# A change to a kernel

A Trainium2 kernel in raw Bass. Each change is traced through the code before it is run; then its result is given, and at the end why.

## The inputs

The reference program's inputs, by name, type and shape:

~~~text
L0_attn_x: float32 [8, 512, 128]
L0_attn_W_rvk: float32 [384, 128]
L0_attn_W_out: float32 [128, 128]
L0_attn_time_decay: float32 [128]
L0_attn_time_first: float32 [128]
L0_ffn_Win: float32 [128, 64]
L0_ffn_bin_: float32 [64]
L0_ffn_W1: float32 [64, 16]
L0_ffn_b1: float32 [64, 16]
L0_ffn_W2: float32 [64, 16]
L0_ffn_b2: float32 [64]
L0_ffn_Wout: float32 [64, 128]
L0_ffn_bout: float32 [128]
L0_c: float32 [8, 128]
L0_wmod: float32 [128, 768]
L1_attn_W_Q: float32 [128, 128]
L1_attn_W_K: float32 [128, 128]
L1_attn_W_V: float32 [128, 128]
L1_attn_W_O: float32 [128, 128]
L1_ffn_w_g: float32 [8, 128]
L1_ffn_c_fc: float32 [8, 128, 512]
L1_ffn_c_proj: float32 [8, 512, 128]
L1_c: float32 [8, 128]
L1_wmod: float32 [128, 768]
L2_attn_W_in: float32 [128, 128]
L2_attn_b_in: float32 [128]
L2_attn_W_qkva: float32 [2048, 128]
L2_attn_b_qkva: float32 [2048]
L2_attn_W_y: float32 [128, 512]
L2_attn_b_y: float32 [128]
L2_attn_W_out: float32 [128, 128]
L2_attn_b_out: float32 [128]
L2_attn_h0_re: float32 [8, 32, 32]
L2_attn_h0_im: float32 [8, 32, 32]
L2_ffn_gate_w: float32 [2, 128]
L2_ffn_w1: float32 [2, 128, 512]
L2_ffn_b1: float32 [2, 512]
L2_ffn_w2: float32 [2, 512, 128]
L2_ffn_b2: float32 [2, 128]
L2_ffn_sw1: float32 [128, 512]
L2_ffn_sb1: float32 [512]
L2_ffn_sw2: float32 [512, 128]
L2_ffn_sb2: float32 [128]
L2_c: float32 [8, 128]
L2_wmod: float32 [128, 768]
L3_attn_Wq: float32 [128, 1024]
L3_attn_Wk: float32 [128, 1024]
L3_attn_Wv: float32 [128, 256]
L3_attn_Wa: float32 [128, 8]
L3_attn_Wb: float32 [128, 8]
L3_attn_Wg: float32 [128, 256]
L3_attn_Wo: float32 [256, 128]
L3_attn_A_log: float32 [8]
L3_attn_dt_bias: float32 [8]
L3_attn_conv_q: float32 [1024, 4]
L3_attn_conv_k: float32 [1024, 4]
L3_attn_conv_v: float32 [256, 4]
L3_attn_o_norm_w: float32 [32]
L3_ffn_W_r: float32 [128, 128]
L3_ffn_W_k: float32 [128, 128]
L3_ffn_W_v: float32 [128, 128]
L3_ffn_mu_r: float32 [128]
L3_ffn_mu_k: float32 [128]
L3_c: float32 [8, 128]
L3_wmod: float32 [128, 768]
~~~

## The kernel

This version passes the check below. Parts that the changes do not touch are left out, as marked.

~~~python
from contextlib import ExitStack
import numpy as np
import concourse.bass as bass
from concourse import mybir
F32 = mybir.dt.float32
U32 = mybir.dt.uint32
ALU = mybir.AluOpType
ACT = mybir.ActivationFunctionType
AX = mybir.AxisListType
C = 128
B = 8
T = 512
# ... lines 13 to 15 left out
LEAST = -37.0
SA, CA, GA, SB_, CB, GB = range(6)
class Steps:
    def __init__(self, steps, stage, counts, unit=1):
        self.steps, self.stage, self.counts, self.unit, self.n = steps, stage, counts, unit, 0
    def did(self, name=None):
        self.n += self.unit
        if name is not None:
            self.counts[self.stage, self.steps.name, name] = self.n
        return self.unit
    def at(self, name):
        return self.counts.get((self.stage, self.steps.name, name), 1)
class Kernel:
    def __init__(self, nc, counts):
        self.nc, self.counts, self.stack, self.w = nc, counts, ExitStack(), {}
        self.ps = self.stack.enter_context(nc.psum_tensor("ps", [128, 8, 512], F32))
        names = ("tensor_steps", "scalar_steps", "vector_steps", "gpsimd_steps", "dma_steps")
        self.sems = [self.stack.enter_context(nc.semaphore(n)) for n in names]
    def sb(self, name, shape, dt=F32, stack=None):
        return (stack or self.stack).enter_context(self.nc.sbuf_tensor(name, shape, dt))
    def stage(self, name):
        pe, act, dve, pool, dma = (Steps(s, name, self.counts, u) for s, u in zip(self.sems, (1, 1, 1, 1, 16)))
        return pe, act, dve, pool, dma
    def end(self):
        with self.nc.Block() as block:
            @block.vector
            def _(v):
                for s in self.sems:
                    v.sem_clear(s)
class Norm:
    def __init__(self, k, st, tag, bank_c, bank_v, x, h, mod, shift, scale, tmp):
        self.k, self.st, self.tag, self.x, self.h, self.tmp = k, st, tag, x, h, tmp
        self.pc, self.pv = k.ps[:, bank_c, :], k.ps[:, bank_v, :]
        self.shift, self.scale = mod[:, shift:shift + 1], mod[:, scale:scale + 1]
    def tensor(self, e):
        pe, act, dve, pool, _ = self.st
# ... lines 52 to 56 left out
        pe, act, dve, pool, _ = self.st
# ... lines 58 to 64 left out
    def vector(self, e):
        pe, act, dve, pool, _ = self.st
        g = self.tag
        e.wait_ge(act.steps, act.at(g + "rs"))
        e.tensor_tensor(self.tmp[:, 1, :], self.pc, self.tmp[:, 2, :], ALU.mult).then_inc(dve.steps, dve.did())
        e.wait_ge(dve.steps, dve.n)
        e.tensor_scalar(self.h, self.tmp[:, 1, :], self.scale, self.shift, ALU.mult, ALU.add).then_inc(dve.steps, dve.did(g + "h"))
def ts(i, n):
    return slice(i * n, (i + 1) * n)
# ... lines 74 to 89 left out
    pe, act, dve, pool, dma = k.stage("load_" + group)
    with k.nc.Block() as block:
        @block.sync
        def _(e):
            for name in GROUPS[group]:
                e.dma_start(k.w[name][:], a[name]).then_inc(dma.steps, dma.did("all"))
            e.wait_ge(dma.steps, dma.at("all"))
# ... lines 97 to 100 left out
    k.X = k.sb("X", [C, B, T])
    k.eps = k.sb("eps", [C, 1])
    k.mod = k.sb("mod", [C, 4, 6, B])
    k.modb = k.sb("modb", [C, 4, 6])
    st = pe, act, dve, pool, dma = k.stage("load")
# ... lines 106 to 110 left out
        def _(e):
            for name, ap in a.items():
                if name in GROUPS["all"] + GROUPS["modulation"]:
                    e.dma_start(k.w[name][:], ap).then_inc(dma.steps, dma.did())
            e.dma_start(k.X[:], a["x"]).then_inc(dma.steps, dma.did("all"))
            e.wait_ge(dma.steps, dma.at("all"))
        @block.scalar
        def _(e):
            e.wait_ge(dma.steps, dma.at("all"))
            e.activation(cT[:], k.w["cT"][:], ACT.Exp, scale=-1.0).then_inc(act.steps, act.did("exp"))
# ... lines 121 to 148 left out
        def _(e):
            e.wait_ge(dve.steps, dve.at("silu"))
            for l in range(4):
                for s in range(6):
                    i = (l * 6 + s) * B
                    ins = e.matmul(k.ps[:, 0, i:i + B], k.w["wmod"][:, l, ts(s, C)], cT[:, l, :], start=True, stop=True)
            ins.then_inc(pe.steps, pe.did("mod"))
# ... lines 156 to 162 left out
    pe, act, dve, pool, dma = k.stage("wkv_prologue")
    with nc.Block() as block:
        @block.scalar
        def _(e):
            e.activation(k.w_decay[:], k.w["decay"][:], ACT.Exp).then_inc(act.steps, act.did("exp"))
        @block.tensor
        def _(e):
            e.matmul(k.ps[:, 0, 0:1], k.w["Wout0"][0:64, :], k.w["b2_0"][0:64, :], start=True, stop=True).then_inc(pe.steps, pe.did("const"))
# ... lines 171 to 186 left out
        xb, h, ks, er, e1, e2, f1, f2, pm, n1, d1, y = (lanes(name, [C, T]) for name in (
            "xb", "h", "k", "er", "e1", "e2", "f1", "f2", "pm", "n1", "d1", "y"))
        pp, aa, bb = (lanes(name, [C, T + 1]) for name in ("pp", "aa", "bb"))
        tmp, modb = lanes("tmp", [C, 3, T]), lanes("modb", [C, 4, 6])
        e2v, n2 = ([tmp[l][:, i, :] for l in range(2)] for i in range(2))
        hid = k.sb("l0_hid", [C, 8, T], stack=s)
        bank = lambda l, i: k.ps[:, 4 * l + i, :]
# ... lines 194 to 354 left out
def flat(ap):
    return ap.rearrange("p a t -> p (a t)")
# ... lines 357 to 361 left out
        pe, act, dve, pool, dma = k.stage("choose")
        with k.nc.Block() as block:
            @block.tensor
            def _(e):
                for b in range(B):
                    ins = e.matmul(k.ps[0:16, 0, 0:16], qbar[:, b, :], kbar[:, b, :], start=(b == 0), stop=(b == B - 1))
                ins.then_inc(pe.steps, pe.did("score"))
# ... lines 369 to 377 left out
            def _(e):
                e.wait_ge(dve.steps, dve.at("idx"))
                e.dma_start(idx_row[0:1, :].rearrange("a (t s) -> a t s", s=3), idx[:, 0:3]).then_inc(dma.steps, dma.did("row"))
                e.wait_ge(dma.steps, dma.at("row"))
        k.end()
def block_attention(k, q1, k1, v1, idx_row):
    nc = k.nc
    NK, BLOCKS = 96, 4
# ... lines 386 to 396 left out
        scored = k.ps[:, 0:4, 0:4 * NK].rearrange("p g (n k) -> p g n k", k=NK)
# ... lines 398 to 535 left out
        ob, xb, h, tmp, modb = lanes("ob", [C, T]), lanes("xb", [C, T]), lanes("h", [C, T]), lanes("tmp", [C, 3, T]), lanes("modb", [C, 4, 6])
        bank = lambda l, i: k.ps[:, 2 * l + i, :]
# ... lines 538 to 557 left out
                def _(e):
                    for l in range(LANES):
                        e.tensor_copy(ob[l][:], flat(o1[:, batch(l), :])).then_inc(pool.steps, pool.did(f"ob{l}"))
                    for l in range(LANES):
                        e.wait_ge(dve.steps, dve.at(f"n{l}h"))
                        e.tensor_copy(flat(h1[:, batch(l), :]), h[l][:]).then_inc(pool.steps, pool.did())
                @block.scalar
                def _(e):
                    e.preload_act_table_set(EXP_LN)
                    for l in range(LANES):
                        n[l].scalar(e)
                        e.activation(flat(k.X[:, batch(l), :]), xb[l][:], ACT.Copy).then_inc(act.steps, act.did())
# ... lines 570 to 584 left out
def route(k, lg, gate_rows):
    E, NT = 8, B * T // C
    CAP = int(1.25 * B * T * 2 / E)
    nc = k.nc
    with ExitStack() as s:
# ... lines 590 to 600 left out
        rows = k.sb("rt_rows", [C, 2, C], stack=s)
        wide = lambda ap: ap.unsqueeze(2).to_broadcast([C, NT, E])
        pe, act, dve, pool, dma = k.stage("route")
        with nc.Block() as block:
# ... lines 605 to 644 left out
                e.tensor_copy(rows[:].rearrange("p a t -> p (a t)"), k.ps[:, 2, 0:2 * C]).then_inc(dve.steps, dve.did("rows"))
# ... lines 646 to 667 left out
            def _(e):
                e.wait_ge(dve.steps, dve.at("rows"))
                for i in range(2):
# ... lines 671 to 680 stand in the diff
        r = k.sb("ex_r", [C, 2, F, T], stack=s)
        hidden = lambda f: k.ps[:, f, :]
        total = lambda b: k.ps[:, 4 + b % 2, :]
        pe, act, dve, pool, dma = k.stage("experts")
# ... lines 685 to 696 stand in the diff
                    b, x = n // E, n % E
                    if x == 0:
                        e.wait_ge(dma.steps, dma.at(f"root{b}"))
# ... lines 700 to 703 left out
                for n in range(N):
                    if n + 1 < N:
                        scaled(n + 1)
                    for f in range(2):
# ... lines 708 to 715 stand in the diff
            def _(e):
                for n in range(N):
# ... lines 718 to 726 left out
            def _(e):
# ... lines 728 to 733 left out
                def down(n):
# ... lines 735 to 737 left out
                    for f in range(F):
                        if f < 2:
                            e.wait_ge(dve.steps, dve.at(f"r{n}{f}"))
                        else:
# ... lines 742 to 780 stand in the diff
        u, xb, h, rs = (sb(name, [C, T]) for name in ("u", "xb", "h", "rs"))
# ... lines 782 to 788 stand in the diff
        unit = sb("unit_qh", [C, 3, T])
# ... lines 790 to 795 left out
        F = [sb("F0", [C, T]), sb("F1", [C, T // 2]), sb("F2", [C, T // 2])]
        E = [sb("E0", [C, T]), sb("E1", [C, T // 2]), sb("E2", [C, T // 2])]
        F3, E3 = sb("F3", [C, 2, T]), sb("E3_lg", [C, 2, T])
        V = sb("V", [C, 4, 8, 96])
        KT = sb("KT", [C, 2, 4, C])
# ... lines 801 to 803 left out
        P = [k.ps[:, i, :] for i in range(8)]
# ... lines 805 to 809 left out
        def later(ap, n):
            return (ap, ap.rearrange("p r (c x) -> p r c x", c=2)[:, :, :, 8:16], ap[:, :, 16:32])[n]
# ... lines 812 to 816 left out
        def half_of(ap, i, later_half):
            if i == 0:
# ... lines 819 to 840 stand in the diff
                        if what == "center":
                            e.tensor_copy(xb[:], flat(k.X[:, bass.ds(mb, 1), :])).then_inc(pool.steps, pool.did("xb"))
# ... lines 843 to 863 left out
                def _(e):
                    def keys(_):
                        for r in range(2):
                            for i in range(4):
# ... lines 868 to 877 stand in the diff
                                e.wait_ge(pe.steps, pe.n)
                            for part, j, n_ in ((part, j, n_) for part in range(2) for j in range(4) for n_ in range(3)):
                                h4 = (turn_ + n_ // 2) % 4
# ... lines 881 to 894 stand in the diff
                            if j:
                                ins.then_inc(pe.steps, pe.did())
# ... lines 897 to 903 stand in the diff
                    def outputs(i):
# ... lines 905 to 910 left out
                        for turn_ in range(4):
                            for part, second, bank in ((part, second, bank) for part in range(2) for second in range(2) for bank in range(2)):
                                j, h4 = (turn_ + bank) % 4, 2 * bank + second
                                rows, t = ts(j, 32), slice(i * C + 32 * j, i * C + 32 * j + 32)
# ... lines 915 to 919 left out
                        for j, part, h4 in ((j, part, h4) for j in range(4) for part in range(2) for h4 in (0, 2, 1, 3)):
                            t = slice(i * C + 32 * j, i * C + 32 * j + 32)
                            ins = e.matmul(P[4 + h4 // 2][ts(h4 % 2, 64), t], H(4 * i + j, sg)[ts(h4, 32), (slice(32, 96), slice(0, 64))[part]],
                                           qs(sg)[ts(h4, 32), part, t], start=False, stop=(part == 1),
                                           tile_position=(32 * h4, 64 * (h4 % 2)), skip_group_check=True)
                        ins.then_inc(pe.steps, pe.did(f"y{i}"))
                    def turn(what):
                        if what == "values":
                            if sg is not None:
                                e.wait_ge(act.steps, act.at("kt1"))
                            for x in range(4):
                                e.matmul(P[6 + x // 2][:, ts(x % 2, 256)], u[:, ts(x, C)], k.w["W_v2"][:, ts(tg, 256)],
                                         start=True, stop=True).then_inc(pe.steps, pe.did(f"v{x // 2}"))
                    def make(what):
                        if what == "center":
                            e.wait_ge(pool.steps, pool.at("xb"))
                            if tg is not None:
                                e.wait_ge(dve.steps, dve.at("v0"))
                            e.matmul(P[6], k.w["center"][:], xb[:], start=True, stop=True).then_inc(pe.steps, pe.did("center"))
                        elif what == "spread":
                            e.wait_ge(act.steps, act.at("square"))
                            if tg is not None:
                                e.wait_ge(dve.steps, dve.at("v1"))
                            e.matmul(P[7], k.w["mean"][:], tmp[:, 0, :], start=True, stop=True).then_inc(pe.steps, pe.did("spread"))
# ... lines 944 to 955 stand in the diff
                                    e.wait_ge(act.steps, act.at("normed"))
                                e.matmul(P[6 + x % 2], k.w["W_qka"][:, j, ri, mg, :], u[:], start=True, stop=True).then_inc(pe.steps, pe.did(f"p{x}"))
                    def out(what):
# ... lines 959 to 966 left out
                            ins.then_inc(pe.steps, pe.did("yz"))
# ... lines 968 to 974 stand in the diff
                        for pair in range(2):
                            e.activation(y[:, copy_g, pair], P[4 + pair], ACT.Copy).then_inc(act.steps, act.did(f"copy{pair}"))
                    def keys(_):
# ... lines 978 to 985 left out
                    def make(what):
# ... lines 987 to 989 left out
                        elif what == "spread":
# ... lines 991 to 993 left out
                            e.activation(tmp[:, 2, :], tmp[:, 1, :], ACT.Exp, scale=-0.5).then_inc(act.steps, act.did("normed"))
                        elif what == "gate":
                            a = tmp[:, 0, :]
# ... lines 997 to 1004 stand in the diff
                                    if mg == 0 and ri == 0:
                                        e.wait_ge(dve.steps, dve.at("u"))
                                    e.activation((mag, spare)[ri], P[6 + x % 2], ACT.Square, bias=bias).then_inc(act.steps, act.did(f"square{ri}"))
# ... lines 1008 to 1041 left out
                    def out(what):
                        if what == "gate":
                            e.wait_ge(dve.steps, dve.at("yz"))
                            inverse_of_one_plus_exp(gate2[:])
                            e.activation(gate2[:], gate2[:], ACT.Exp, scale=-1.0).then_inc(act.steps, act.did("yz"))
# ... lines 1047 to 1054 stand in the diff
                        e.wait_ge(pe.steps, pe.at(f"s{i}"))
                        if i >= 2:
                            e.wait_ge(pe.steps, pe.at(f"y{i - 2}"))
                        whole = lambda ap: ap.rearrange("p (a x) -> p a x", a=8)
# ... lines 1059 to 1079 stand in the diff
                        if what == "center":
                            e.tensor_copy(k.modb[:], k.mod[:, :, :, bass.ds(mb, 1)].rearrange("p l s a -> p l (s a)")).then_inc(dve.steps, dve.did("modb"))
# ... lines 1082 to 1085 left out
                            e.tensor_scalar(h[:], tmp[:, 1, :], m[:, CA:CA + 1], m[:, SA:SA + 1], ALU.mult, ALU.add).then_inc(dve.steps, dve.did("normed"))
# ... lines 1087 to 1091 left out
                        elif what == "gated":
                            e.wait_ge(act.steps, act.at("z"))
                            e.tensor_tensor(u[:], u[:], tmp[:, 0, :], ALU.mult).then_inc(dve.steps, dve.did("u"))
# ... lines 1095 to 1100 stand in the diff
                        if what == "decays":
                            for plane in (R, I):
                                e.tensor_tensor(unit[:, plane], raw[:, tg, 2, plane - 1], rs[:], ALU.mult).then_inc(dve.steps, dve.did("unit"))
# ... lines 1104 to 1190 left out
                    def out(what):
# ... lines 1192 to 1198 left out
                        elif what == "gated":
                            e.wait_ge(act.steps, act.at("yz"))
                            e.tensor_tensor(h2[:], h2[:], gate2[:], ALU.mult).then_inc(dve.steps, dve.did("gated"))
                        elif what == "last":
# ... lines 1203 to 1209 stand in the diff
            @block.vector
            def _(e):
# ... lines 1212 to 1214 left out
                    e.memset(t[:], 0.0).then_inc(dve.steps, dve.did())
# ... lines 1216 to 1231 stand in the diff
        lanes = lambda name, shape: [k.sb(f"m_{name}{l}", shape, stack=s) for l in range(2)]
        xb, h, tmp, masked, modb = (lanes(name, shape) for name, shape in
# ... lines 1234 to 1236 left out
        gate = k.sb("m_gate", [C, C], stack=s)
        bias = k.sb("m_bias", [C, 1], stack=s)
        P = [k.ps[:, i, :] for i in range(8)]
        pe, act, dve, pool, dma = k.stage("mlp2_start")
        with nc.Block() as block:
            @block.vector
            def _(e):
                e.tensor_tensor(dw[:], k.w["gate_w2"][:, 1:2], k.w["gate_w2"][:, 0:1], ALU.subtract).then_inc(dve.steps, dve.did())
                e.tensor_reduce(bias[:], k.w["b2_2"][:], AX.X, ALU.add).then_inc(dve.steps, dve.did())
                e.wait_ge(dve.steps, dve.n)
                e.tensor_copy(gate[:], dw[:, 0:1].to_broadcast([C, C])).then_inc(dve.steps, dve.did())
# ... lines 1248 to 1258 left out
                def _(e):
                    for l in range(2):
                        e.tensor_copy(xb[l][:], flat(k.X[:, batch(l), :])).then_inc(pool.steps, pool.did(f"xb{l}"))
                @block.tensor
                def _(e):
                    def down(i):
                        l, p_, f = order[i]
                        e.wait_ge(act.steps, act.at(f"r{i}"))
                        e.matmul(total(l), k.w["w2_2"][:, p_, f, :], r[:, i % 4, :], start=(i % 12 == 0), stop=(i % 12 == 11)).then_inc(pe.steps, pe.did(f"d{i}"))
# ... lines 1268 to 1312 left out
def delta_rule(k):
    nc = k.nc
    TAPS, NH, NT = 4, 8, 4
    with ExitStack() as s:
# ... lines 1317 to 1319 left out
        xb = k.sb("d_xb", [C, T], stack=s)
        hp = k.sb("d_hp", [C, T + 3], stack=s)
        QK = k.sb("d_QK", [C, 2, NH, T], stack=s)
        KT = k.sb("d_KT", [C, NT, NH, C], stack=s)
        VG = k.sb("d_values_gates", [C, 2, NT, 256], stack=s)
        V, G = VG[:, 0], VG[:, 1]
# ... lines 1326 to 1331 left out
        D = k.sb("d_D", [C, 2, 4, C], stack=s)
# ... lines 1333 to 1335 left out
        F, X, W = (k.sb("d_" + n, [C, 2, 4, 32], stack=s) for n in ("F", "X", "W"))
        rv, zz, ze, o1 = (k.sb("d_" + n, [C, 2, 4, 32], stack=s) for n in ("r", "zz", "ze", "o1"))
        P = [k.ps[:, i, :] for i in range(8)]
        m = k.modb[:, 3, :]
        pe, act, dve, pool, dma = k.stage("delta_start")
        with nc.Block() as block:
            @block.scalar
            def _(e):
                e.activation(neg_a[:], k.w["A_log"][:], ACT.Exp).then_inc(act.steps, act.did("a"))
            @block.vector
            def _(e):
                e.memset(hp[:, 0:3], 0.0).then_inc(dve.steps, dve.did())
                for j in range(TAPS):
                    e.tensor_tensor(w_v[:, j], k.w["Wv3"][:], k.w["conv_v"][:, j], ALU.mult).then_inc(dve.steps, dve.did())
                e.wait_ge(act.steps, act.at("a"))
                e.tensor_scalar(neg_a[:], neg_a[:], -1.0, None, ALU.mult).then_inc(dve.steps, dve.did())
# ... lines 1352 to 1357 left out
                def _(e):
                    src = k.dram["conv_qk"][n].rearrange("(a j) f -> a j f", a=1)
                    e.dma_start(taps, src.to_broadcast([C, TAPS, 8 * C])).then_inc(dma.steps, dma.did("taps"))
                @block.vector
                def _(e):
                    e.wait_ge(dma.steps, dma.at("taps"))
                    for j in range(TAPS):
                        e.tensor_tensor(w_qk[:, j, n], k.w["Wqk3"][:, n], taps[:, j], ALU.mult).then_inc(dve.steps, dve.did())
# ... lines 1366 to 1667 left out
                                e.tensor_tensor(ze[:, u], zz[:, u], wide("end", i, u, 32), ALU.mult).then_inc(dve.steps, dve.did(f"z{n}"))
# ... lines 1669 to 1701 left out
                            e.tensor_tensor(four("end"), four("gtot"), four("gc"), ALU.subtract).then_inc(dve.steps, dve.did("p_gc"))
# ... lines 1703 to 1743 left out
                def _(e):
                    e.wait_ge(pe.steps, pe.at("oT1"))
                    e.activation(OT[:, 1], P[1], ACT.Copy).then_inc(act.steps, act.did("oT"))
# ... lines 1747 to 1766 left out
def channel_mix(k):
    nc = k.nc
    with ExitStack() as s:
        lanes = lambda name, shape: [k.sb(f"c_{name}{l}", shape, stack=s) for l in range(2)]
        xb, dl, xr, xk, kk, rr = (lanes(n, [C, T]) for n in ("xb", "dl", "xr", "xk", "kk", "rr"))
        hp, tmp, modb = lanes("hp", [C, T + 1]), lanes("tmp", [C, 3, T]), lanes("modb", [C, 4, 6])
        bank = lambda l, i: k.ps[:, 4 * l + i, :]
        m = [modb[l][:, 3, :] for l in range(2)]
        with nc.Fori(0, B // 2) as pair:
# ... lines 1776 to 1780 left out
                def _(e):
                    for l in range(2):
                        e.tensor_copy(xb[l][:], flat(k.X[:, batch(l), :])).then_inc(pool.steps, pool.did(f"xb{l}"))
                    for l in range(2):
                        e.wait_ge(act.steps, act.at(f"k{l}"))
                        e.tensor_tensor(kk[l][:], kk[l][:], kk[l][:], ALU.mult).then_inc(pool.steps, pool.did(f"k2{l}"))
# ... lines 1787 to 1836 left out
            k.end()
def build(nc, a, counts, upto=99, first=0):
# ... lines 1839 to 1844 stand in the diff
                load(k, a, "layers01", s)
                wkv_mlp_prologue(k, s)
                q1 = k.sb("q1", [C, B, T], stack=s)
                k1 = k.sb("k1", [C, B, T], stack=s)
                v1 = k.sb("v1", [C, B, T], stack=s)
                qbar = k.sb("qbar", [C, B, 16], stack=s)
# ... lines 1851 to 1857 stand in the diff
                    block_attention(k, q1, k1, v1, idx_row)
# ... lines 1859 to 1869 stand in the diff
                routed_mlp(k)
# ... lines 1871 to 1878 left out
        pe, act, dve, pool, dma = k.stage("store")
        with nc.Block() as block:
            @block.sync
            def _(e):
                e.dma_start(a["out"], k.X[:]).then_inc(dma.steps, dma.did("out"))
                e.wait_ge(dma.steps, dma.at("out"))
# ... lines 1885 to 1933 left out
    s_, t_ = np.arange(C)[:, None] % 32, np.arange(32)[None]
# ... lines 1935 to 1942 left out
    rows = lambda v: c(np.broadcast_to(v[None], (C,) + v.shape))
# ... lines 1944 to 1952 left out
    s_, t_ = np.arange(C)[:, None], np.arange(C)[None]
# ... lines 1954 to 1964 left out
    counts, arrays = {}, layouts(inputs)
# ... lines 1966 to 1975 left out
~~~

## The check

Each version is built for the chip and then run in the instruction-level simulator with its race detector on. The run must end, and the outputs must be finite and agree with the reference within bounds. A version can fail by a data race, a semaphore race, a deadlock, NaN or inf, wrong values, a read of memory that it has not written, or a refusal by the build. The simulator fills memory that was never written with NaN and refuses most reads of bytes that still belong to an earlier tile.

## Change 1, to the kernel above

~~~diff
--- before.py
+++ after.py
@@ -671,10 +671,10 @@
                     e.dma_start(gate_rows[ts(i, 4), :].rearrange("x (n t) -> (x n) t", t=C), rows[:, i, :]).then_inc(dma.steps, dma.did("rows"))
                 e.wait_ge(dma.steps, dma.at("rows"))
         k.end()
-def experts(k, h1, gate_rows):
+def experts(k, h1, gate_rows, h_rows, batches):
     nc = k.nc
     E, F = 8, 4
-    N = B * E
+    N = batches * E
     with ExitStack() as s:
         root = k.sb("ex_root", [C, 2, E, T], stack=s)
         hs = k.sb("ex_hs", [C, 3, T], stack=s)
@@ -685,12 +685,14 @@
         with nc.Block() as block:
             @block.sync
             def _(e):
-                for b in range(B):
+                for b in range(batches):
                     if b >= 2:
                         e.wait_ge(dve.steps, dve.at(f"hs{8 * b - 9}"))
                     src = gate_rows[:, ts(b, T)].rearrange("(a x) t -> a x t", a=1)
                     e.dma_start(root[:, b % 2], src.to_broadcast([C, E, T])).then_inc(dma.steps, dma.did(f"root{b}"))
                     e.wait_ge(dma.steps, dma.at(f"root{b}"))
+                e.dma_start(h_rows, h1[:]).then_inc(dma.steps, dma.did("h"))
+                e.wait_ge(dma.steps, dma.at("h"))
             @block.vector
             def _(e):
                 def scaled(n):
@@ -708,8 +710,8 @@
                         e.wait_ge(act.steps, act.at(f"r{n}{f}"))
                         e.tensor_tensor(r[:, n % 2, f], r[:, n % 2, f], r[:, n % 2, f], ALU.mult).then_inc(dve.steps, dve.did(f"r{n}{f}"))
                     if n % E == 0 and n or n == N - 1:
-                        b = n // E - 1 if n < N - 1 else B - 1
-                        e.wait_ge(pe.steps, pe.at(f"y{b}"))
+                        b = n // E - 1 if n < N - 1 else batches - 1
+                        e.wait_ge(pe.steps, pe.at(f"d{E * b + E - 1}{F - 1}"))
                         xb = flat(k.X[:, b:b + 1, :])
                         e.scalar_tensor_tensor(xb, total(b), k.mod[:, 1, GB, b:b + 1], xb, ALU.mult, ALU.add).then_inc(dve.steps, dve.did(f"x{b}"))
             @block.scalar
@@ -742,39 +744,16 @@
                             e.wait_ge(act.steps, act.at(f"q{n}{f}"))
                         e.matmul(total(b), k.w["c_proj"][:, x, f, :], r[:, n % 2, f], start=(x == 0 and f == 0),
                                  stop=(x == E - 1 and f == F - 1)).then_inc(pe.steps, pe.did(f"d{n}{f}"))
-                        if x == E - 1 and f == F - 1:
-                            pe.counts[pe.stage, pe.steps.name, f"y{b}"] = pe.n
                 up(0)
                 for n in range(N):
                     if n + 1 < N:
                         up(n + 1)
                     down(n)
         k.end()
-class Silu:
-    def __init__(self, st, tag, psum, bias, out, tmp, ready):
-        self.st, self.tag, self.psum, self.bias, self.out, self.tmp, self.ready = st, tag, psum, bias, out, tmp, ready
-    def vector(self, e):
-        pe, act, dve, pool, _ = self.st
-        g, a = self.tag, self.tmp[:, 0, :]
-        e.wait_ge(pe.steps, pe.at(self.ready))
-        e.tensor_scalar(self.out, self.psum, self.bias, None, ALU.add).then_inc(dve.steps, dve.did())
-        e.wait_ge(dve.steps, dve.n)
-        e.tensor_scalar(a, self.out, LEAST, None, ALU.max).then_inc(dve.steps, dve.did(g + "z"))
-        e.wait_ge(act.steps, act.at(g + "i"))
-        e.tensor_tensor(self.out, self.out, a, ALU.mult).then_inc(dve.steps, dve.did(g + "o"))
-    def scalar(self, e):
-        pe, act, dve, pool, _ = self.st
-        g, a = self.tag, self.tmp[:, 0, :]
-        e.wait_ge(dve.steps, dve.at(g + "z"))
-        e.activation(a, a, ACT.Exp, scale=-1.0).then_inc(act.steps, act.did())
-        e.wait_ge(act.steps, act.n)
-        e.activation(a, a, ACT.Ln, bias=1.0).then_inc(act.steps, act.did())
-        e.wait_ge(act.steps, act.n)
-        e.activation(a, a, ACT.Exp, scale=-1.0).then_inc(act.steps, act.did(g + "i"))
 R, I = 1, 2
 KI, KR = 0, 1
 LOG_MIN = -19.0
-def gla(k):
+def gla(k, a, gate_rows, h_rows):
     nc = k.nc
     with ExitStack() as s:
         sb = lambda name, shape: k.sb("g_" + name, shape, stack=s)
@@ -782,7 +761,11 @@
         tmp = sb("tmp", [C, 3, T])
         mag, spare, ln1 = (tmp[:, i, :] for i in range(3))
         modo = sb("modo", [C, 4, 6])
-        h2, gate2, o2 = (sb(name, [C, T]) for name in ("h2", "gate2", "o2"))
+        h2, gate2, o2 = xb, h, xb
+        modx = sb("modx", [C, 4, 6])
+        hx = sb("hx", [C, T])
+        hs, fc, proj = sb("hs", [C, 2, T]), sb("fc", [C, 2, T]), sb("proj", [C, 2, 4, C])
+        r = sb("hidden", [C, 5, T])
         raw = sb("raw_qka", [C, 2, 3, 2, T])
         Q = [sb("Q0", [C, 3, T]), sb("Q1", [C, 3, T // 2]), sb("Q2", [C, 3, T // 2])]
         K = [sb(f"K{i}", [C, 2, T]) for i in range(3)]
@@ -819,22 +802,43 @@
                 return ap
             return blk(ap, 16 * i)[:, :, 8 * i:] if later_half else blk(ap, 16 * i)[:, :, :8 * i]
         packed = lambda ap, i: ap if i == 0 else blk(ap, 8 * i)
-        ORDER = (("copy", 0), ("keys", 0), ("scores", 0), ("turn", "decays"), ("turn", "values"), ("gains", 0), ("scores", 1), ("make", "center"),
-                 ("sums", 0), ("states", 0), ("gains", 1), ("make", "spread"), ("outputs", 0), ("turn", "run0"), ("make", "normed"), ("scores", 2),
-                 ("sums", 1), ("states", 1), ("make", "hidden"), ("gains", 2), ("outputs", 1), ("turn", "run1"), ("make", "gate"), ("sums", 2),
-                 ("states", 2), ("make", "gated"), ("turn", "blocks"), ("make", "project"), ("scores", 3), ("turn", "carry"), ("gains", 3),
-                 ("outputs", 2), ("make", "units"), ("turn", "turned"), ("sums", 3), ("states", 3), ("out", "hidden"), ("outputs", 3),
-                 ("out", "gate"), ("turn", "split"), ("out", "gated"), ("out", "last"))
+        ORDER = (("copy", 0), ("keys", 0), ("scores", 0), ("turn", "decays"), ("gains", 0), ("make", "center"), ("mlp", 0), ("sums", 0), ("states", 0),
+                 ("make", "spread"), ("mlp", 1), ("outputs", 0), ("make", "normed"), ("turn", "values"), ("mlp", 2), ("scores", 1), ("turn", "run0"),
+                 ("gains", 1), ("mlp", 3), ("make", "hidden"), ("mlp", 4), ("sums", 1), ("states", 1), ("mlp", 5), ("outputs", 1), ("make", "gate"),
+                 ("mlp", 6), ("scores", 2), ("turn", "run1"), ("gains", 2), ("mlp", 7), ("make", "gated"), ("mlp", 8), ("make", "decay"),
+                 ("turn", "blocks"), ("mlp", 9), ("sums", 2), ("states", 2), ("make", "query"), ("outputs", 2), ("mlp", 10), ("scores", 3), ("make", "key"),
+                 ("turn", "carry"), ("gains", 3), ("mlp", 11), ("make", "units"), ("turn", "turned"), ("mlp", 12), ("sums", 3), ("states", 3), ("mlp", 13),
+                 ("make", "logs"), ("out", "hidden"), ("outputs", 3), ("mlp", 14), ("out", "gate"), ("mlp", 15), ("turn", "split"), ("out", "gated"),
+                 ("mlp", 16), ("out", "last"), ("mlp", 17))
+        PAIR = {"decay": (0, 1), "query": (2, 3), "key": (4, 5)}
         PRODUCTS = [(j, ri) for j in (2, 0, 1) for ri in range(2)]
-        def stage(name, copy_g, sg, tg, mb, mg, ob):
+        def stage(name, copy_g, sg, tg, mb, mg, ob, eb, half):
             st = pe, act, dve, pool, dma = k.stage(name)
-            has = {"copy": copy_g is not None, "turn": tg is not None, "make": mg is not None, "out": ob is not None}
+            has = {"copy": copy_g is not None, "turn": tg is not None, "make": mg is not None, "out": ob is not None, "mlp": half is not None}
             def in_turn(**does):
                 for what, which in ORDER:
                     if has.get(what, sg is not None) and what in does:
-                        if what != "make" or mg == 0 or which in ("project", "units"):
+                        if what != "make" or mg == 0 or which in ("decay", "query", "key", "units", "logs"):
                             does[what](which)
             with nc.Block() as block:
+                @block.sync
+                def _(e):
+                    if half is not None:
+                        if half == 0:
+                            e.dma_start(hx[:], flat(h_rows[:, bass.ds(eb, 1), :])).then_inc(dma.steps, dma.did("hx"))
+                        for n in range(4):
+                            x = 4 * half + n
+                            if n >= 2:
+                                e.wait_ge(pe.steps, pe.at(f"u{4 * n - 5}"))
+                            root = gate_rows[x:x + 1, bass.ds(eb * T, T)]
+                            e.dma_start(hs[:, n % 2], root.to_broadcast([C, T])).then_inc(dma.steps, dma.did(f"root{n}"))
+                            e.dma_start(fc[:, n % 2], a["c_fc"][:, x, :]).then_inc(dma.steps, dma.did(f"fc{n}"))
+                            if n >= 2:
+                                e.wait_ge(pe.steps, pe.at(f"d{4 * n - 5}"))
+                            elif n == 1 and half:
+                                e.wait_ge(pe.steps, pe.at("last3"))
+                            e.dma_start(proj[:, n % 2], a["c_proj"][:, x]).then_inc(dma.steps, dma.did(f"proj{n}"))
+                        e.wait_ge(dma.steps, dma.at("proj3"))
                 @block.gpsimd
                 def _(e):
                     def make(what):
@@ -868,10 +872,9 @@
                                 ins = e.transpose(P[6 + r][:, ts(i, C)], ks(sg)[:, r, ts(i, C)], k.w["ident"][:])
                             ins.then_inc(pe.steps, pe.did(f"kt{r}"))
                     def scores(i):
-                        odd = i % 2
-                        if i >= 2:
-                            e.wait_ge(dve.steps, dve.at(f"s{i - 2}"))
-                            e.wait_ge(dve.steps, dve.at(f"h{i - 2}"))
+                        if i:
+                            e.wait_ge(dve.steps, dve.at(f"s{i - 1}"))
+                            e.wait_ge(dve.steps, dve.at(f"h{i - 1}"))
                         for turn_ in range(4):
                             if turn_:
                                 ins.then_inc(pe.steps, pe.did())
@@ -881,14 +884,13 @@
                                 t, r = slice(i * C + 32 * j, i * C + 32 * j + 32), ts(h4, 32)
                                 keys_, planes = (K[n_][r, KR, t], slice(1, 3)) if part == 0 else (K[n_][r, KI, t], slice(0, 2))
                                 col = 64 * h4 + (256 if n_ == 1 else 0)
-                                scored = P[2 * odd + n_ // 2][ts(j, 32), col:col + 64].rearrange("p (r x) -> p r x", r=2)
+                                scored = P[n_ // 2][ts(j, 32), col:col + 64].rearrange("p (r x) -> p r x", r=2)
                                 ins = e.matmul(later(scored, n_), keys_, queries(n_, planes, r, 4 * i + j),
                                                start=(turn_ == 0 and part == 0 and n_ != 1), stop=(part == 1),
                                                tile_position=(32 * h4, 32 * j), skip_group_check=True)
                         ins.then_inc(pe.steps, pe.did(f"s{i}"))
                         e.wait_ge(pe.steps, pe.n)
                     def gains(i):
-                        odd = i % 2
                         if i == 0:
                             e.wait_ge(act.steps, act.at("kt1"))
                         for j in range(4):
@@ -897,7 +899,7 @@
                                 e.wait_ge(pe.steps, pe.n)
                             rows = ts(j, 32)
                             for part, h4 in ((part, h4) for part in range(2) for h4 in range(4)):
-                                ins = e.matmul(P[2 * odd + 1][ts(h4, 32), 256 + j * 64:320 + j * 64], KT[rows, (KR, KI)[part], i, ts(h4, 32)],
+                                ins = e.matmul(P[1][ts(h4, 32), 256 + j * 64:320 + j * 64], KT[rows, (KR, KI)[part], i, ts(h4, 32)],
                                                V[rows, i, 4 * sg + h4, (slice(32, 96), slice(0, 64))[part]], start=(part == 0), stop=(part == 1),
                                                tile_position=(32 * j, 32 * h4))
                         ins.then_inc(pe.steps, pe.did(f"g{i}"))
@@ -944,12 +946,13 @@
                         elif what == "hidden":
                             e.wait_ge(dve.steps, dve.at("normed"))
                             e.matmul(P[6], k.w["W_in2"][:], h[:], start=True, stop=True).then_inc(pe.steps, pe.did("z"))
-                        elif what == "project":
-                            if mg == 0:
+                        elif what in PAIR:
+                            if what == "decay" and mg == 0:
                                 e.wait_ge(dve.steps, dve.at("u"))
-                            elif tg is not None:
+                            elif what == "decay" and tg is not None:
                                 e.wait_ge(dve.steps, dve.at("v1"))
-                            for x, (j, ri) in enumerate(PRODUCTS):
+                            for x in PAIR[what]:
+                                j, ri = PRODUCTS[x]
                                 if x >= 2:
                                     e.wait_ge(act.steps, act.at(f"p{x - 2}"))
                                 elif mg == 0:
@@ -968,7 +971,32 @@
                         elif what == "last":
                             e.wait_ge(dve.steps, dve.at("gated"))
                             e.matmul(P[7], k.w["W_out2"][:], h2[:], start=True, stop=True).then_inc(pe.steps, pe.did("out"))
-                    in_turn(keys=keys, scores=scores, gains=gains, outputs=outputs, turn=turn, make=make, out=out)
+                    def down(i, at_last):
+                        n, f = i // 4, i % 4
+                        if not at_last:
+                            e.wait_ge(act.steps, act.at(f"q{i}"))
+                            if f == 0:
+                                e.wait_ge(dma.steps, dma.at(f"proj{n}"))
+                        slot = (11 + i) % 5 if at_last else (16 * half + i) % 5
+                        e.matmul(P[3], proj[:, n % 2, f, :], r[:, slot], start=(half == 0 and i == 0),
+                                 stop=(half == 1 and i == 15 and not at_last)).then_inc(pe.steps, pe.did(f"last{f}" if at_last else f"d{i}"))
+                    def mlp(i):
+                        n, f = i // 4, i % 4
+                        if i < 16:
+                            if f == 0:
+                                e.wait_ge(dve.steps, dve.at(f"hs{n}"))
+                                e.wait_ge(dma.steps, dma.at(f"fc{n}"))
+                            if i:
+                                e.wait_ge(act.steps, act.at(f"r{i - 1}"))
+                            e.matmul(P[2], fc[:, n % 2, ts(f, C)], hs[:, n % 2], start=True, stop=True).then_inc(pe.steps, pe.did(f"u{i}"))
+                            if i >= 4:
+                                down(i - 4, False)
+                            elif half:
+                                down(12 + i, True)
+                        elif i == 16 and half:
+                            for x in range(12, 16):
+                                down(x, False)
+                    in_turn(keys=keys, scores=scores, gains=gains, outputs=outputs, turn=turn, make=make, out=out, mlp=mlp)
                 @block.scalar
                 def _(e):
                     def copy(_):
@@ -997,8 +1025,9 @@
                             e.wait_ge(dve.steps, dve.at("z"))
                             inverse_of_one_plus_exp(a)
                             e.activation(a, a, ACT.Exp, scale=-1.0).then_inc(act.steps, act.did("z"))
-                        elif what == "project":
-                            for x, (j, ri) in enumerate(PRODUCTS):
+                        elif what in PAIR:
+                            for x in PAIR[what]:
+                                j, ri = PRODUCTS[x]
                                 bias = k.w["b_qka"][:, j, ri, mg:mg + 1]
                                 e.wait_ge(pe.steps, pe.at(f"p{x}"))
                                 if j == 2:
@@ -1047,8 +1076,15 @@
                         elif what == "last":
                             e.wait_ge(pe.steps, pe.at("out"))
                             e.activation(o2[:], P[7], ACT.Identity, bias=k.w["b_out2"][:, 0:1]).then_inc(act.steps, act.did("out"))
+                    def mlp(i):
+                        if i < 16:
+                            slot = (16 * half + i) % 5
+                            e.wait_ge(pe.steps, pe.at(f"u{i}"))
+                            e.activation(r[:, slot], P[2], ACT.Relu).then_inc(act.steps, act.did(f"r{i}"))
+                            e.wait_ge(act.steps, act.n)
+                            e.activation(r[:, slot], r[:, slot], ACT.Square).then_inc(act.steps, act.did(f"q{i}"))
                     e.preload_act_table_set(EXP_LN)
-                    in_turn(copy=copy, keys=keys, make=make, turn=turn, out=out)
+                    in_turn(copy=copy, keys=keys, make=make, turn=turn, out=out, mlp=mlp)
                 @block.vector
                 def _(e):
                     def sums(i):
@@ -1059,21 +1095,21 @@
                         s_ = whole(S[:, i % 2].rearrange("p h r t -> p (h r t)"))
                         t_ = whole(S2[:])
                         msk = lambda n_: k.w["gla_mask"][:, n_:n_ + 1, :].to_broadcast([C, 8, 32])
-                        bank = P[2 * (i % 2)]
+                        bank = P[0]
                         e.tensor_tensor(s_, whole(bank[:, 0:256]), msk(0), ALU.mult).then_inc(dve.steps, dve.did())
                         e.tensor_tensor(later(t_, 1), later(whole(bank[:, 256:512]), 1), later(msk(1), 1), ALU.mult).then_inc(dve.steps, dve.did())
                         e.wait_ge(dve.steps, dve.n)
                         e.tensor_tensor(later(s_, 1), later(s_, 1), later(t_, 1), ALU.add).then_inc(dve.steps, dve.did())
                         e.wait_ge(dve.steps, dve.n)
                         e.wait_ge(pe.steps, pe.at(f"g{i}"))
-                        e.tensor_tensor(later(s_, 2), later(s_, 2), later(whole(P[2 * (i % 2) + 1][:, 0:256]), 2), ALU.add).then_inc(dve.steps, dve.did(f"s{i}"))
+                        e.tensor_tensor(later(s_, 2), later(s_, 2), later(whole(P[1][:, 0:256]), 2), ALU.add).then_inc(dve.steps, dve.did(f"s{i}"))
                     def states(i):
                         e.wait_ge(pe.steps, pe.at(f"g{i}"))
                         for j in range(4):
                             c_ = 4 * i + j
                             new, end = H(c_ + 1, sg), 32 * c_ + 31
                             e.scalar_tensor_tensor(new[:, 32:96], H(c_, sg)[:, 32:96], F3[:, sg, end:end + 1],
-                                                   P[2 * (i % 2) + 1][:, 256 + j * 64:320 + j * 64], ALU.mult, ALU.add).then_inc(dve.steps, dve.did())
+                                                   P[1][:, 256 + j * 64:320 + j * 64], ALU.mult, ALU.add).then_inc(dve.steps, dve.did())
                             e.wait_ge(dve.steps, dve.n)
                             e.tensor_scalar(new[:, 0:32], new[:, 64:96], -1.0, None, ALU.mult).then_inc(dve.steps, dve.did(f"h{i}"))
                     def make(what):
@@ -1095,6 +1131,7 @@
                         elif what == "units":
                             e.wait_ge(act.steps, act.at("square1"))
                             e.scalar_tensor_tensor(mag, mag, 1e-18, spare, ALU.max, ALU.add).then_inc(dve.steps, dve.did("mag"))
+                        elif what == "logs":
                             e.wait_ge(act.steps, act.at("rs"))
                             e.scalar_tensor_tensor(E3[:, mg], E3[:, mg], LOG_MIN, ln1, ALU.max, ALU.subtract).then_inc(dve.steps, dve.did())
                     def turn(what):
@@ -1203,7 +1240,21 @@
                             e.wait_ge(act.steps, act.at("out"))
                             x = flat(k.X[:, bass.ds(ob, 1), :])
                             e.scalar_tensor_tensor(x, o2[:], modo[:, 2, GA:GA + 1], x, ALU.mult, ALU.add).then_inc(dve.steps, dve.did())
-                    in_turn(sums=sums, states=states, make=make, turn=turn, out=out)
+                    def mlp(i):
+                        if i in (0, 2, 6, 10):
+                            n = (i + 2) // 4
+                            if i == 0 and half == 0:
+                                e.wait_ge(dma.steps, dma.at("hx"))
+                            e.wait_ge(dma.steps, dma.at(f"root{n}"))
+                            e.tensor_tensor(hs[:, n % 2], hx[:], hs[:, n % 2], ALU.mult).then_inc(dve.steps, dve.did(f"hs{n}"))
+                        elif i == 15 and half:
+                            e.tensor_copy(modx[:], k.mod[:, :, :, bass.ds(eb, 1)].rearrange("p l s a -> p l (s a)")).then_inc(dve.steps, dve.did("modx"))
+                        elif i == 17 and half:
+                            e.wait_ge(pe.steps, pe.at("d15"))
+                            e.wait_ge(dve.steps, dve.at("modx"))
+                            x = flat(k.X[:, bass.ds(eb, 1), :])
+                            e.scalar_tensor_tensor(x, P[3], modx[:, 1, GB:GB + 1], x, ALU.mult, ALU.add).then_inc(dve.steps, dve.did())
+                    in_turn(sums=sums, states=states, make=make, turn=turn, out=out, mlp=mlp)
             k.end()
         pe, act, dve, pool, dma = k.stage("gla_start")
         with nc.Block() as block:
@@ -1216,16 +1267,18 @@
                 e.tensor_copy(H0[:, :, 32:96], k.w["h0"][:]).then_inc(dve.steps, dve.did())
                 e.tensor_scalar(H0[:, :, 0:32], k.w["h0"][:, :, 32:64], -1.0, None, ALU.mult).then_inc(dve.steps, dve.did())
         k.end()
-        stage("gla_make", None, None, None, 0, 0, None)
-        stage("gla_turn", None, None, 0, 0, 1, None)
-        stage("gla_scan0_first", None, 0, 1, 1, 0, None)
-        stage("gla_scan1_first", 0, 1, 0, 1, 1, None)
-        with nc.Fori(1, B - 1) as b:
-            stage("gla_scan0", 1, 0, 1, b + 1, 0, b - 1)
-            stage("gla_scan1", 0, 1, 0, b + 1, 1, None)
-        stage("gla_scan0_last", 1, 0, 1, None, None, B - 2)
-        stage("gla_scan1_last", 0, 1, None, None, None, None)
-        stage("gla_out_last", 1, None, None, None, None, B - 1)
+        stage("gla_make", None, None, None, 0, 0, None, 1, 0)
+        stage("gla_turn", None, None, 0, 0, 1, None, 1, 1)
+        stage("gla_scan0_first", None, 0, 1, 1, 0, None, 2, 0)
+        stage("gla_scan1_first", 0, 1, 0, 1, 1, None, 2, 1)
+        with nc.Fori(1, B - 2) as b:
+            stage("gla_scan0", 1, 0, 1, b + 1, 0, b - 1, b + 2, 0)
+            stage("gla_scan1", 0, 1, 0, b + 1, 1, None, b + 2, 1)
+        stage("gla_scan0_late", 1, 0, 1, B - 1, 0, B - 3, None, None)
+        stage("gla_scan1_late", 0, 1, 0, B - 1, 1, None, None, None)
+        stage("gla_scan0_last", 1, 0, 1, None, None, B - 2, None, None)
+        stage("gla_scan1_last", 0, 1, None, None, None, None, None, None)
+        stage("gla_out_last", 1, None, None, None, None, B - 1, None, None)
 def routed_mlp(k):
     nc = k.nc
     with ExitStack() as s:
@@ -1839,6 +1892,8 @@
     k = Kernel(nc, counts)
     k.dram = a
     with k.stack:
+        gate_rows = nc.dram_tensor("gate_rows", (8, B * T), F32).ap()
+        h_rows = nc.dram_tensor("h_rows", (C, B, T), F32).ap()
         load_weights(k, a)
         if first <= 0:
             with ExitStack() as s:
@@ -1851,7 +1906,6 @@
                 kbar = k.sb("kbar", [C, B, 16], stack=s)
                 idx_row = k.sb("idx_row", [1, 48], U32, stack=s)
                 lg = k.sb("router_logits", [C, B, 32], stack=s)
-                gate_rows = nc.dram_tensor("gate_rows", (8, B * T), F32).ap()
                 layer0(k, q1, k1, v1, qbar, kbar)
                 if upto >= 1:
                     choose_blocks(k, qbar, kbar, idx_row)
@@ -1859,11 +1913,11 @@
                     attention_out(k, q1, k1, lg)
                 if upto >= 2:
                     route(k, lg, gate_rows)
-                    experts(k, k1, gate_rows)
+                    experts(k, k1, gate_rows, h_rows, 1)
         if first <= 3 <= upto:
             with ExitStack() as s:
                 load(k, a, "gla", s)
-                gla(k)
+                gla(k, a, gate_rows, h_rows)
         if first <= 4 <= upto:
             with ExitStack() as s:
                 load(k, a, "mlp2", s)
~~~

### Trace

1. Hunks in order.
 - `experts`: takes `h_rows` and `batches`, sets N = 8·batches, adds a store of `h1` to DRAM, and swaps the name `y{b}` for `d{..}{..}`.
 - `Silu` goes and `gla` gains arguments.
 - Buffers: `h2, gate2, o2` become aliases of `xb, h, xb`. New SBUF: `modx, hx, hs, fc, proj, hidden`.
 - `ORDER` is rewritten, and `project` is split into decay/query/key.
 - A sync queue is added to each stage.
 - Scores and gains drop to banks P[0], P[1]. The new mlp uses P[2], P[3].
 - `units` is split by `logs`. Act, vector and tensor gain `mlp`.
 - The stage calls gain `eb, half`.
 - `gate_rows` moves up and `h_rows` is new in DRAM.

2. `experts` with `batches` = 1: N = 8 and n runs 0..7. At n = 7, b = 0, and the wait is `d{8*0+7}{3}` = "d73", which `did(f"d{n}{f}")` sets. Sync issues root0 (16), waits for it, then issues h (32) and waits for it. Each DMA is alone in flight. `h_rows` is (C, B, T) and k1 is [C, B, T], so the shapes agree. X for batch 0 is finished here, and batches 1..7 must come from gla.

3. Batch bookkeeping. The make/turn stages carry eb = 1, the two first scans 2, and the loop b = 1..5 carries 3..7, so all seven are covered. Does center read X[mb] before its update? scan0_first has mb = 1, updated at the end of gla_turn. Loop trip b reads mb = b+1: at b = 1 that is batch 2, updated in scan1_first; at b = 5 it is batch 6, updated in trip 4. The late stage reads batch 7, updated in trip 5. The outputs ob are 0..4, then 5, 6, 7. This closes.

4. Banks. `scores(i)` now waits for `s{i-1}` and `h{i-1}` before rewriting P[0] and P[1]. In `ORDER`, scores 1 follows states 0, scores 2 follows states 1, and scores 3 follows states 2, so those waits can be met. P[2] is rewritten only after `r{i-1}`. P[3] starts at half 0, i = 0 and stops at half 1, i = 15. No printed line puts another user on P[2] or P[3].

5. The sync queue, half 0. It issues hx (16), root0 (32), fc0 (48), proj0 (64), root1 (80), fc1 (96) and proj1 (112) with no wait between them, all on `dma.steps`. Vector waits for hx at 16 and root0 at 32, and tensor for fc0 at 48. Can other increments meet those waits? The Trainium skill's DMA page says two DMAs in flight on one semaphore let a wait pass before the earlier one has fully landed, and that completion is not FIFO per issuing engine. By that rule root0's early engine increments can fill the count for hx. This is a possible semaphore race, and it depends on completion order.

6. Reuse on the sync queue. n = 2 waits for u3 before hs[0] and fc[0] are overwritten, and for d3 before proj[0]. n = 3 waits for u7 and d7. In half 1, proj[1] waits for last3. Vector takes hs2 at mlp 6, and root2 needs u3 and, in half 1, last3, both of which tensor issues at mlp 3. hs3 at mlp 10 needs sync past d3, which tensor issues at mlp 7. No cycle here.

7. Hidden slots. Half 0 writes chunk i in slot i % 5, so 12, 13, 14, 15 sit in 2, 3, 4, 0. Half 1 calls `down(12 + i, True)` with `slot = (11 + i) % 5 if at_last`. With argument 12 that is 23 % 5 = 3, then 4, 0, 1. Chunk 13 is therefore multiplied by `proj[:, 1, 0]`, chunk 14 by f = 1, chunk 15 by f = 2, and slot 1 (half 1's own chunk 0) by f = 3. Ordering holds: at mlp 3 tensor has waited for r2, whose count lies past q0. The result is finite and wrong for tokens gated to expert 3 or expert 4, in batches 1..7.

8. `ORDER` on the tensor queue, stage by stage. The old order had ("turn", "values") before ("make", "center"). The new one has decays, gains 0, center, mlp 0, sums 0, states 0, spread, mlp 1, outputs 0, normed, and only then values. Which waits assumed the old place? In tensor's `make`, unchanged: center has `if tg is not None: e.wait_ge(dve.steps, dve.at("v0"))`, and spread has the same with "v1". These guard P[6] and P[7] against the values matmuls.
 - gla_make: tg is None, so no wait.
 - gla_turn: tg = 0 but mg = 1, and `in_turn` skips center and spread.
 - scan0_first: sg = 0, tg = 1, mg = 0. Both waits are live.

9. Can v0 arrive in scan0_first? The matmuls that fill P[6] and P[7] with values stand in tensor's `turn("values")`, marked `pe.did(f"v{x // 2}")`, behind center on the same in-order queue. The vector lines that set v0 are left out. By name, and by the guards on P[6] and P[7], they drain those matmuls in `turn("values")`. The printed vector decays branch sets only "unit".

 Vector reaches values only after its own normed step, whose `ORDER` place is earlier. That step depends on act's normed, which follows from spread, which follows from center. So tensor waits at center for a vector count that needs tensor's later matmuls, and vector cannot get there without center either. If v0's count were met by unrelated earlier increments it would have to be lower than normed's, but v0 is numbered in the vector queue's `ORDER` at values, after sums 0, states 0 and normed. The count cannot be reached. This closes as a standstill.

10. The semaphore is cleared at each stage's `k.end()`, so no leftover from gla_turn satisfies the wait, and `counts` is keyed by stage. The default of 1 in `at` applies only to names not yet counted.

11. Remaining places. The `xb` alias for h2 and o2 is written in out steps late in the stage, after center's matmul has read it. `h` as gate2 comes after tensor's hidden product. Decay's waits for `u` or v1 come after values, so they can be met. `modx` is copied at 15 and awaited at 17. The SBUF total cannot be formed from the printed lines; the net growth is roughly 18 KiB per partition.

12. Weighing. Three faults stand: the shared DMA semaphore (possible, by completion order, already in gla_make), the shifted slot (finite wrong values, seen only at the comparison), and the center wait for v0 in scan0_first. The last holds on every schedule and stops the run before any output can be compared. The forecast is a deadlock, with a semaphore race as the nearest alternative.

Verdict before the run: it deadlocks (chance of passing: 3 in 100).

### Result

The version failed with a semaphore race.

~~~text
SemaphoreRace: DVE (I-3431) waits for semaphore $104 dma_steps >= 16, which can be met by SP (I-3212) (incremented it to 16) and also by SP (I-3218) (incremented it to 112): on hardware the wait may pass after either.
~~~

## Trying a fix

Step 5: vector's wait for `hx` at 16 can pass after the DMA that raises `dma_steps` to 112, `proj1`. Each DMA must complete before the next starts. Steps 7 and 9 stand too: the slot becomes `i % 5`, and `values` again precedes `center`.

~~~diff
--- before.py
+++ after.py
@@ -803,6 +803,6 @@
             return blk(ap, 16 * i)[:, :, 8 * i:] if later_half else blk(ap, 16 * i)[:, :, :8 * i]
         packed = lambda ap, i: ap if i == 0 else blk(ap, 8 * i)
-        ORDER = (("copy", 0), ("keys", 0), ("scores", 0), ("turn", "decays"), ("gains", 0), ("make", "center"), ("mlp", 0), ("sums", 0), ("states", 0),
-                 ("make", "spread"), ("mlp", 1), ("outputs", 0), ("make", "normed"), ("turn", "values"), ("mlp", 2), ("scores", 1), ("turn", "run0"),
+        ORDER = (("copy", 0), ("keys", 0), ("scores", 0), ("turn", "decays"), ("turn", "values"), ("gains", 0), ("make", "center"), ("mlp", 0), ("sums", 0), ("states", 0),
+                 ("make", "spread"), ("mlp", 1), ("outputs", 0), ("make", "normed"), ("mlp", 2), ("scores", 1), ("turn", "run0"),
                  ("gains", 1), ("mlp", 3), ("make", "hidden"), ("mlp", 4), ("sums", 1), ("states", 1), ("mlp", 5), ("outputs", 1), ("make", "gate"),
                  ("mlp", 6), ("scores", 2), ("turn", "run1"), ("gains", 2), ("mlp", 7), ("make", "gated"), ("mlp", 8), ("make", "decay"),
@@ -827,4 +827,5 @@
                         if half == 0:
                             e.dma_start(hx[:], flat(h_rows[:, bass.ds(eb, 1), :])).then_inc(dma.steps, dma.did("hx"))
+                            e.wait_ge(dma.steps, dma.n)
                         for n in range(4):
                             x = 4 * half + n
@@ -833,5 +834,7 @@
                             root = gate_rows[x:x + 1, bass.ds(eb * T, T)]
                             e.dma_start(hs[:, n % 2], root.to_broadcast([C, T])).then_inc(dma.steps, dma.did(f"root{n}"))
+                            e.wait_ge(dma.steps, dma.n)
                             e.dma_start(fc[:, n % 2], a["c_fc"][:, x, :]).then_inc(dma.steps, dma.did(f"fc{n}"))
+                            e.wait_ge(dma.steps, dma.n)
                             if n >= 2:
                                 e.wait_ge(pe.steps, pe.at(f"d{4 * n - 5}"))
@@ -839,5 +842,5 @@
                                 e.wait_ge(pe.steps, pe.at("last3"))
                             e.dma_start(proj[:, n % 2], a["c_proj"][:, x]).then_inc(dma.steps, dma.did(f"proj{n}"))
-                        e.wait_ge(dma.steps, dma.at("proj3"))
+                            e.wait_ge(dma.steps, dma.n)
                 @block.gpsimd
                 def _(e):
@@ -978,5 +981,5 @@
                             if f == 0:
                                 e.wait_ge(dma.steps, dma.at(f"proj{n}"))
-                        slot = (11 + i) % 5 if at_last else (16 * half + i) % 5
+                        slot = i % 5 if at_last else (16 * half + i) % 5
                         e.matmul(P[3], proj[:, n % 2, f, :], r[:, slot], start=(half == 0 and i == 0),
                                  stop=(half == 1 and i == 15 and not at_last)).then_inc(pe.steps, pe.did(f"last{f}" if at_last else f"d{i}"))
~~~

With one DMA in flight, every later increment follows those that a wait counted. The early `values` restores the order that the `v0` and `v1` guards assume, and slots 2, 3, 4, 0 match half 0's writes. The new waits on sync need only DMA completions, so they add no cycle. The risks left are the split of `project`, the aliases of `xb` and `h`, and the rest of `ORDER`, which rest partly on left-out lines. Passing is more likely than not. Chance of passing: 66 in 100.

The patched version passed the check.

The pass confirms that the waits on `dma.n` close the race, on the simulator and not on a chip. No run tested the moved `values` or the slot alone, and the move leans on left-out lines that set `v0`. "Each DMA must complete before the next starts" is too strong: a semaphore per slot, or one wait for a group's full sum, would do. The patch gives up all overlap among a stage's loads.

## Why change 1 failed

The rule stands in the message and in the Trainium skill's DMA page: engines finish independently, so two DMAs in flight on one semaphore can fill each other's count. A chip could be harmed, since vector could multiply a partly landed `hx` (not run). Before the change these stages had no sync queue; the loads awaited only the total "all", and `experts` awaited each `root{b}` before the next.

The trace in hindsight. Step 5 found the real fault, but named only root0 as the rival of hx and closed with "This is a possible semaphore race, and it depends on completion order." The race needs no unlucky run: the checker objects to any wait that unordered increments can meet in more than one way, and the seven DMAs issued before the wait for u3 show that on paper.

Step 12 put the `v0` standstill above it. It placed the race "already in gla_make" and the standstill in `scan0_first`, but did not draw the conclusion: the stage list begins with `gla_make`, where half is 0, so the race is met first.

Step 9's standstill agrees with the printed guards but was not run, and the lines that set v0 are left out; the patched version puts `values` before `center` again, so its pass does not show whether the standstill was real. Step 7's slot fault recounts correctly: chunk 12 lies in slot 12 % 5 = 2, while `(11 + i) % 5` gives 3. It was not run alone either, and the patched version reads `i % 5`.

To carry over. When a change queues several DMAs on one semaphore, list those in flight at each wait for less than their total: if a later one can be issued both before that wait passes and before the DMAs that it counts have completed, the wait is unsafe, and the first stage that runs it decides which fault is met first.
